# Prologue rework: initial loads redistributed over the two DMA queues, and the Vector engine's quantisation chain interleaved with the first units' statistics and masking

A Trainium2 kernel in raw Bass, reviewed for correctness before it was run.

## The reference

~~~python
import numpy as np
import jax
import jax.numpy as jnp
def _softmax(x, axis=-1):
    return jax.nn.softmax(x, axis=axis)
def _gelu(x):
    return jax.nn.gelu(x, approximate=True)
def _silu(x):
    return jax.nn.silu(x)
def _sigmoid(x):
    return jax.nn.sigmoid(x)
def _layernorm(x, axis=-1, eps=1e-05):
    m = jnp.mean(x, axis=axis, keepdims=True)
    v = jnp.var(x, axis=axis, keepdims=True)
    return (x - m) / jnp.sqrt(v + eps)
def _scatter_add(tgt, idx, src, axis=0):
    return tgt.at[idx].add(src)
def _segment_sum(src, seg, n):
    return jax.ops.segment_sum(src, seg, n)
kernel_name = 'mk_prb_d1_jaxref_r8_5249ec'
def setup_inputs(seed: int=0):
    np.random.seed(seed)
    _w = jnp.asarray
    def _L0_attn_setup():
        import jax, jax.numpy as jnp
        import numpy as np
        N_EMBD = 128
        BLOCK_SIZE = 256
        ATTN_SPAN = 32
        LN_EPS = 1e-05
        def _band_mask(T, span, dtype):
            ones = jnp.ones((T, T), dtype=dtype)
            return jnp.tril(ones, 0) * (1.0 - jnp.tril(ones, -span))
        def _layer_norm(h, w, b):
            mu = jnp.mean(h, axis=-1, keepdims=True)
            var = jnp.var(h, axis=-1, keepdims=True)
            return (h - mu) * jax.lax.rsqrt(var + LN_EPS) * w + b
        key = jax.random.key(seed)
        k_x, k_w, k_b, k_lw = jax.random.split(key, 4)
        B, T, C = (4, BLOCK_SIZE, N_EMBD)
        x = jax.random.normal(k_x, (B, T, C), dtype=jnp.float32)
        lim = 1.0 / np.sqrt(C)
        W_qkv = jax.random.uniform(k_w, (C, 3 * C), minval=-lim, maxval=lim, dtype=jnp.float32)
        b_qkv = jax.random.uniform(k_b, (3 * C,), minval=-lim, maxval=lim, dtype=jnp.float32)
        ln_w = jnp.ones((C,), dtype=jnp.float32)
        ln_b = jnp.zeros((C,), dtype=jnp.float32)
        return {'x': x, 'W_qkv': W_qkv, 'b_qkv': b_qkv, 'ln_w': ln_w, 'ln_b': ln_b}
    _L0_attn_in = _L0_attn_setup()
    def _L0_ffn_setup():
        import jax, jax.numpy as jnp
        import numpy as np
        INT4_QMAX = 7.0
        def simulate_quantize_int4(w):
            scale = jnp.max(jnp.abs(w)) / INT4_QMAX
            q = jnp.clip(jnp.round(w / scale), -8.0, 7.0)
            return q * scale
        key = jax.random.key(seed)
        k_x, k_w, k_bias, k_a, k_b = jax.random.split(key, 5)
        d_in, features, rank = (128, 128, 16)
        x = jax.random.normal(k_x, (4, 1024, d_in), dtype=jnp.float32)
        kernel = jax.random.normal(k_w, (d_in, features), dtype=jnp.float32)
        bias = jax.random.normal(k_bias, (features,), dtype=jnp.float32)
        a = jax.random.normal(k_a, (d_in, rank), dtype=jnp.float32) * (1.0 / np.sqrt(d_in))
        b = jax.random.normal(k_b, (rank, features), dtype=jnp.float32) * 0.01
        return {'x': x, 'kernel': kernel, 'bias': bias, 'a': a, 'b': b}
    _L0_ffn_in = _L0_ffn_setup()
    _d = {'L0_attn_x': _L0_attn_in['x'], 'L0_attn_W_qkv': _L0_attn_in['W_qkv'], 'L0_attn_b_qkv': _L0_attn_in['b_qkv'], 'L0_attn_ln_w': _L0_attn_in['ln_w'], 'L0_attn_ln_b': _L0_attn_in['ln_b'], 'L0_ffn_kernel': _L0_ffn_in['kernel'], 'L0_ffn_bias': _L0_ffn_in['bias'], 'L0_ffn_a': _L0_ffn_in['a'], 'L0_ffn_b': _L0_ffn_in['b']}
    _x0 = _d['L0_attn_x']
    _d['L0_attn_x'] = jax.random.normal(jax.random.fold_in(jax.random.key(seed), 1), (4, 1024, 128), dtype=_x0.dtype)
    del _x0
    return _d
def reference(L0_attn_x, L0_attn_W_qkv, L0_attn_b_qkv, L0_attn_ln_w, L0_attn_ln_b, L0_ffn_kernel, L0_ffn_bias, L0_ffn_a, L0_ffn_b):
    def _L0_attn_ref(x, W_qkv, b_qkv, ln_w, ln_b):
        import jax, jax.numpy as jnp
        import numpy as np
        N_EMBD = 128
        BLOCK_SIZE = 256
        ATTN_SPAN = 32
        LN_EPS = 1e-05
        def _band_mask(T, span, dtype):
            ones = jnp.ones((T, T), dtype=dtype)
            return jnp.tril(ones, 0) * (1.0 - jnp.tril(ones, -span))
        def _layer_norm(h, w, b):
            mu = jnp.mean(h, axis=-1, keepdims=True)
            var = jnp.var(h, axis=-1, keepdims=True)
            return (h - mu) * jax.lax.rsqrt(var + LN_EPS) * w + b
        B, T, C = x.shape
        qkv = x @ W_qkv + b_qkv
        q, k, v = jnp.split(qkv, 3, axis=-1)
        scale = np.sqrt(C * ATTN_SPAN).astype(np.float32)
        scores = jnp.einsum('bid,bjd->bij', q, k) / scale
        scores = scores * _band_mask(T, ATTN_SPAN, x.dtype)[None, :, :]
        out = jnp.einsum('bij,bjd->bid', scores, v)
        return _layer_norm(out, ln_w, ln_b)
    def _L0_ffn_ref(x, kernel, bias, a, b):
        import jax, jax.numpy as jnp
        import numpy as np
        INT4_QMAX = 7.0
        def simulate_quantize_int4(w):
            scale = jnp.max(jnp.abs(w)) / INT4_QMAX
            q = jnp.clip(jnp.round(w / scale), -8.0, 7.0)
            return q * scale
        w = simulate_quantize_int4(kernel)
        y = jnp.einsum('bsd,df->bsf', x, w) + bias
        lora = jnp.einsum('bsr,rf->bsf', jnp.einsum('bsd,dr->bsr', x, a), b)
        return y + lora
    x = L0_attn_x
    xn = _layernorm(x, axis=-1)
    x = x + _L0_attn_ref(xn, L0_attn_W_qkv, L0_attn_b_qkv, L0_attn_ln_w, L0_attn_ln_b) + _L0_ffn_ref(xn, L0_ffn_kernel, L0_ffn_bias, L0_ffn_a, L0_ffn_b)
    return x
_drawn_inputs = setup_inputs
def setup_inputs(seed=0):
    import zlib
    import numpy as np
    out = dict(_drawn_inputs(seed))
    spreads = {'L0_attn_ln_w': (1.0, 0.6), 'L0_attn_ln_b': (0.0, 0.8)}
    factors = {'L0_attn_b_qkv': 4.042, 'L0_ffn_a': 8.0, 'L0_ffn_b': 8.0}
    for name, (base, spread) in spreads.items():
        noise = np.random.default_rng([zlib.crc32(name.encode()), seed]).standard_normal(out[name].shape)
        drawn = base * np.exp(spread * noise) if base else spread * noise
        out[name] = jnp.asarray(drawn.astype(out[name].dtype))
    for name, factor in factors.items():
        out[name] = (out[name] * factor).astype(out[name].dtype)
    return out
~~~

## The kernel before

This version passed the check below.

~~~python
import concourse.bass as bass
from concourse import mybir
from contextlib import ExitStack
F32 = mybir.dt.float32
I32 = mybir.dt.int32
ALU = mybir.AluOpType
ACT = mybir.ActivationFunctionType
AX = mybir.AxisListType
def band_block_kernel(nc, x, w_qkv, b_qkv, ln_w, ln_b, w_ffn, bias_ffn, lora_a, lora_b, out):
    C = 128
    B, T, _ = x.shape
    TILES = 4
    UTOK = TILES * C
    HALFU = TILES // 2
    HTOK = HALFU * C
    HEAD = 3
    UNITS = T // UTOK
    SPAN = 32
    REACH = C + SPAN
    HALF = C // 2
    RANK = lora_a.shape[1]
    EPS = 1e-5
    SCORE_SCALE = 1.0 / float(C * SPAN) ** 0.5
    QMAX = 7.0
    ROUND = 12582912.0
    TOP12 = -4096
    WARM = (9, 2, 0)
    assert UNITS == 2 and x.shape[2] == C
    x_v = x.rearrange("b (u k p) c -> b u p k c", u=UNITS, p=C)
    out_v = out.rearrange("b (u k p) c -> b u p k c", u=UNITS, p=C)
    with ExitStack() as ctx:
        def sb(name, shape, dt=F32):
            return ctx.enter_context(nc.sbuf_tensor(name, shape, dt))
        def pb(name, shape=(128, 512)):
            return ctx.enter_context(nc.psum_tensor(name, list(shape), F32))
        def sem(name):
            return ctx.enter_context(nc.semaphore(name))
        wqkv_sb = sb("wqkv_sb", [C, 3 * C])
        bqkv_rows = sb("bqkv_rows", [3, C])
        bias_share = sb("bias_share", [C, 3])
        bias_rows = sb("bias_rows", [2, C])
        wf_raw = sb("wf_raw", [C, C])
        a_sb = sb("a_sb", [C, RANK])
        b_sb = sb("b_sb", [RANK, C])
        lnw_b = sb("lnw_b", [C, C])
        ident = sb("ident", [C, C])
        centre = sb("centre", [C, C])
        ones = sb("ones", [C, C])
        inv_rows = sb("inv_rows", [2, C])
        mask = sb("mask", [C, REACH])
        minus_half = sb("minus_half", [C, TILES])
        eps_col = sb("eps_col", [C, TILES])
        qkvT = sb("qkvT", [C, 3 * C])
        warm_out = sb("warm_out", [C, 1])
        g_sb = sb("g_sb", [C, C])
        wv_sb = sb("wv_sb", [C, C])
        aT_sb = sb("aT_sb", [RANK, C])
        wf_sb = sb("wf_sb", [C, C])
        small = sb("small", [C, 12])
        amax, gmax, q0, e7a, e7, scale, rscale, nrscale, sc_hi, sc_lo = (small[:, n:n + 1] for n in range(10))
        dmax = sb("dmax", [C, C])
        quo = sb("quo", [C, C])
        quo_hi = sb("quo_hi", [C, C])
        quo_lo = sb("quo_lo", [C, C])
        res = sb("res", [C, 4, C])
        quo2 = sb("quo2", [C, C])
        qint = sb("qint", [C, C])
        qclip = sb("qclip", [C, C])
        wq4 = sb("wq4", [C, C])
        x_sb = sb("x_sb", [C, B * UNITS * TILES, C])
        stats = [sb(f"stats{h}", [C, TILES, 6]) for h in range(2)]
        meanvar = [sb(f"meanvar{h}", [C, TILES, 2]) for h in range(2)]
        vareps = [sb(f"vareps{h}", [C, TILES]) for h in range(2)]
        rstd = [sb(f"rstd{h}", [C, TILES]) for h in range(2)]
        mr = [sb(f"mr{h}", [C, TILES]) for h in range(2)]
        shift = [sb(f"shift{h}", [C, TILES]) for h in range(2)]
        xt = [sb(f"xt{h}", [C, TILES, C]) for h in range(2)]
        xt_carry = sb("xt_carry", [C, C])
        xtT = [sb(f"xtT{h}", [C, UTOK]) for h in range(2)]
        zT = [sb(f"zT{h}", [C, UTOK]) for h in range(2)]
        sm = [sb(f"sm{h}", [C, TILES, REACH]) for h in range(2)]
        sxT = [sb(f"sxT{h}", [C, UTOK]) for h in range(2)]
        sq_junk = sb("sq_junk", [C, TILES, C])
        ssq = [sb(f"ssq{h}", [C, TILES]) for h in range(2)]
        vareps2 = [sb(f"vareps2{h}", [C, TILES]) for h in range(2)]
        rstd2 = [sb(f"rstd2{h}", [C, TILES]) for h in range(2)]
        att = [sb(f"att{h}", [C, TILES, C]) for h in range(2)]
        xy = [sb(f"xy{h}", [C, TILES, C]) for h in range(2)]
        res_out = [sb(f"res_out{h}", [C, TILES, C]) for h in range(2)]
        w_ps = pb("w_ps")
        xT_ps = pb("xT_ps")
        z_ps = pb("z_ps")
        s_ps = [pb(f"s_ps{n}") for n in range(2)]
        sx_ps = pb("sx_ps")
        o_ps = [pb("o_ps"), w_ps]
        y_ps = pb("y_ps")
        qkvT_ps = (w_ps, xT_ps, y_ps)
        last_sx = (sx_ps, z_ps)
        last_o = (w_ps, xT_ps)
        wqkv_in, bqkv_in, biasf_in, lnb_in, wf_in, a_in, b_in, lnw_in = (
            sem(n) for n in ("wqkv_in", "bqkv_in", "biasf_in", "lnb_in", "wf_in", "a_in", "b_in", "lnw_in"))
        x_first_in = sem("x_first_in")
        x_in = [sem(f"x_in{h}") for h in range(2)]
        stored = [sem(f"stored{h}") for h in range(2)]
        ones_set = sem("ones_set")
        ident_set = sem("ident_set")
        centre_set = sem("centre_set")
        mask_set = sem("mask_set")
        pool_chain = sem("pool_chain")
        s_ps_zeroed = sem("s_ps_zeroed")
        bias_done = sem("bias_done")
        bias_share_chain = sem("bias_share_chain")
        qkvT_done = sem("qkvT_done")
        qkvT_ready = sem("qkvT_ready")
        aT_done = sem("aT_done")
        aT_ready = sem("aT_ready")
        g_done = sem("g_done")
        g_ready = sem("g_ready")
        wv_done = sem("wv_done")
        wv_ready = sem("wv_ready")
        dmax_ready = sem("dmax_ready")
        gmax_done = sem("gmax_done")
        dve_chain = sem("dve_chain")
        wq4_ready = sem("wq4_ready")
        wf_done = sem("wf_done")
        wf_ready = sem("wf_ready")
        bn_done = sem("bn_done")
        stats_ready = sem("stats_ready")
        vareps_chain = sem("vareps_chain")
        rstd_ready = sem("rstd_ready")
        shift_chain = sem("shift_chain")
        shift_ready = sem("shift_ready")
        xt_head_ready = sem("xt_head_ready")
        xt_tail_ready = sem("xt_tail_ready")
        carry_ready = sem("carry_ready")
        xT_done = sem("xT_done")
        xtT_ready = sem("xtT_ready")
        z_done = sem("z_done")
        zT_ready = sem("zT_ready")
        s_done = sem("s_done")
        sm_ready = sem("sm_ready")
        sx_done = sem("sx_done")
        sxT_ready = sem("sxT_ready")
        o_done = sem("o_done")
        ssq_ready = sem("ssq_ready")
        rstd2_chain = sem("rstd2_chain")
        rstd2_ready = sem("rstd2_ready")
        att_ready = sem("att_ready")
        y_done = sem("y_done")
        xy_ready = sem("xy_ready")
        res_ready = [sem(f"res_ready{h}") for h in range(2)]
        half_sx_done = sem("half_sx_done")
        half_sxT_ready = sem("half_sxT_ready")
        half_o_done = sem("half_o_done")
        half_ssq_ready = sem("half_ssq_ready")
        weighted = sem("weighted")
        def unit_of_x(i, h, k, count=1):
            first = (2 * i + h) * TILES + k
            if isinstance(first, int):
                return x_sb[:, first:first + count, :]
            return x_sb[:, bass.ds(first, count), :]
        block = ctx.enter_context(nc.Block())
        @block.sync
        def _(sp):
            for h in range(UNITS):
                sp.sem_inc(stored[h], 16)
            sp.dma_start(x_sb[:, 0:HALFU, :], x_v[0, 0, :, 0:HALFU, :]).then_inc(x_first_in, 16)
            sp.dma_start(x_sb[:, HALFU:TILES, :], x_v[0, 0, :, HALFU:TILES, :]).then_inc(x_in[0], 16)
            sp.dma_start(bqkv_rows[:, :], b_qkv.rearrange("(n c) -> n c", c=C)).then_inc(bqkv_in, 16)
            sp.dma_start(x_sb[:, TILES:2 * TILES, :], x_v[0, 1]).then_inc(x_in[1], 16)
            sp.dma_start(a_sb[:, :], lora_a).then_inc(a_in, 16)
            sp.wait_ge(x_in[0], 16)
            sp.dma_start(x_sb[:, 2 * TILES:3 * TILES, :], x_v[1, 0]).then_inc(x_in[0], 16)
            sp.dma_start(b_sb[:, :], lora_b).then_inc(b_in, 16)
            sp.dma_start(bias_rows[0:1, :], bias_ffn.rearrange("(a n) -> a n", a=1)).then_inc(biasf_in, 16)
            sp.dma_start(bias_rows[1:2, :], ln_b.rearrange("(a n) -> a n", a=1)).then_inc(lnb_in, 16)
            sp.wait_ge(x_in[1], 16)
            sp.dma_start(x_sb[:, 3 * TILES:4 * TILES, :], x_v[1, 1]).then_inc(x_in[1], 16)
            sp.dma_start(lnw_b[:, :], ln_w.rearrange("(a n) -> a n", a=1).to_broadcast([C, C])).then_inc(lnw_in, 16)
            with sp.Fori(2, B) as i:
                for h in range(UNITS):
                    sp.wait_ge(x_in[h], 16 * i)
                    sp.dma_start(x_sb[:, bass.ds((2 * i + h) * TILES, TILES), :], x_v[i, h]).then_inc(x_in[h], 16)
            with sp.Fori(0, B - 1) as i:
                for h in range(UNITS):
                    sp.wait_ge(res_ready[h], i + 1)
                    sp.dma_start(out_v[i, h], res_out[h][:, :, :]).then_inc(stored[h], 16)
            sp.wait_ge(res_ready[0], B)
            sp.dma_start(out_v[B - 1, 0], res_out[0][:, :, :]).then_inc(stored[0], 16)
            for n in range(2):
                half = slice(n * HALFU, (n + 1) * HALFU)
                sp.wait_ge(res_ready[1], B + n)
                sp.dma_start(out_v[B - 1, 1, :, half, :], res_out[1][:, half, :]).then_inc(stored[1], 16)
            sp.wait_ge(stored[0], 16 * (B + 1))
            sp.wait_ge(stored[1], 16 * (B + 2))
        @block.gpsimd
        def _(pool):
            nc.gpsimd.memset(ones[:, :], 1.0).then_inc(ones_set, 1)
            nc.gpsimd.memset(centre[:, :], -1.0 / C)
            nc.gpsimd.memset(inv_rows[:, :], 1.0 / C)
            nc.gpsimd.memset(ident[:, :], 0.0)
            nc.gpsimd.memset(minus_half[:, :], -0.5)
            nc.gpsimd.memset(eps_col[:, :], EPS)
            nc.gpsimd.memset(mask[:, :], 1.0).then_inc(pool_chain, 1)
            pool.wait_ge(pool_chain, 1)
            nc.gpsimd.affine_select(out=centre[:, :], in_=centre[:, :], compare_op=ALU.not_equal,
                                    fill=1.0 - 1.0 / C, base=0, pattern=[[-1, C]],
                                    channel_multiplier=1).then_inc(centre_set, 1)
            nc.gpsimd.affine_select(out=ident[:, :], in_=ident[:, :], compare_op=ALU.not_equal, fill=1.0,
                                    base=0, pattern=[[-1, C]], channel_multiplier=1).then_inc(ident_set, 1)
            nc.gpsimd.affine_select(out=mask[:, :], in_=mask[:, :], compare_op=ALU.is_ge, fill=0.0,
                                    base=0, pattern=[[1, REACH]], channel_multiplier=-1).then_inc(pool_chain, 1)
            pool.wait_ge(pool_chain, 2)
            nc.gpsimd.affine_select(out=mask[:, :], in_=mask[:, :], compare_op=ALU.is_ge, fill=0.0,
                                    base=SPAN - 1, pattern=[[-1, REACH]],
                                    channel_multiplier=1).then_inc(mask_set, 1)
            def inverse_deviation(i, h):
                u = 2 * i + h
                pool.wait_ge(stats_ready, u + 1)
                if not isinstance(u, int) or u >= 2:
                    pool.wait_ge(xt_head_ready, u - 1)
                nc.gpsimd.tensor_tensor(vareps[h][:, :], meanvar[h][:, :, 1], eps_col[:, :],
                                        ALU.add).then_inc(vareps_chain, 1)
                pool.wait_ge(vareps_chain, u + 1)
                nc.gpsimd.tensor_tensor(rstd[h][:, :], vareps[h][:, :], minus_half[:, :],
                                        ALU.pow).then_inc(rstd_ready, 1)
            def second_norm(i, h):
                u = 2 * i + h
                if isinstance(u, int) and u == 2 * B - 1:
                    pool.wait_ge(half_ssq_ready, 2)
                else:
                    pool.wait_ge(ssq_ready, u + 1)
                nc.gpsimd.tensor_tensor(vareps2[h][:, :], ssq[h][:, :], eps_col[:, :],
                                        ALU.add).then_inc(rstd2_chain, 1)
                pool.wait_ge(rstd2_chain, u + 1)
                nc.gpsimd.tensor_tensor(rstd2[h][:, :], vareps2[h][:, :], minus_half[:, :],
                                        ALU.pow).then_inc(rstd2_ready, 1)
            def finish(i, h):
                u = 2 * i + h
                pool.wait_ge(att_ready, u + 1)
                pool.wait_ge(xy_ready, u + 1)
                pool.wait_ge(stored[h], 16 * (i + 1))
                nc.gpsimd.tensor_tensor(res_out[h][:, :, :], att[h][:, :, :], xy[h][:, :, :],
                                        ALU.add).then_inc(res_ready[h], 1)
            for u in range(3):
                inverse_deviation(u // 2, u % 2)
            inverse_deviation(1, 1)
            second_norm(0, 0)
            with pool.Fori(0, B - 2) as i:
                inverse_deviation(i + 2, 0)
                finish(i, 0)
                second_norm(i, 1)
                inverse_deviation(i + 2, 1)
                finish(i, 1)
                second_norm(i + 1, 0)
            finish(B - 2, 0)
            second_norm(B - 2, 1)
            finish(B - 2, 1)
            for h in range(UNITS):
                second_norm(B - 1, h)
        @block.scalar
        def _(act):
            act.dma_start(wqkv_sb[:, :], w_qkv).then_inc(wqkv_in, 16)
            act.dma_start(wf_raw[:, :], w_ffn).then_inc(wf_in, 16)
            act.wait_ge(ones_set, 1)
            nc.scalar.activation(warm_out[:, :], ones[:, 0:1], ACT.Square)
            def evacuate_xT(i, h):
                act.wait_ge(xT_done, 2 * i + h + 1)
                nc.scalar.activation(xtT[h][:, :], xT_ps[:, :], ACT.Copy).then_inc(xtT_ready, 1)
            def evacuate_z(i, h):
                act.wait_ge(z_done, 2 * i + h + 1)
                nc.scalar.activation(zT[h][:, :], z_ps[:, :], ACT.Copy).then_inc(zT_ready, 1)
            def evacuate_sx(i, h):
                act.wait_ge(sx_done, 2 * i + h + 1)
                nc.scalar.activation(sxT[h][:, :], sx_ps[:, :], ACT.Copy).then_inc(sxT_ready, 1)
            def square_sums(i, h):
                act.wait_ge(o_done, 2 * i + h + 1)
                for k in range(TILES):
                    last = nc.scalar.activation(sq_junk[:, k, :], o_ps[h][:, k * C:(k + 1) * C], ACT.Square,
                                                scale=float(C) ** -0.5,
                                                accum_out=ssq[h][:, k:k + 1])
                last.then_inc(ssq_ready, 1)
            def keep_carry(i):
                act.wait_ge(xt_tail_ready, 2 * i + 1)
                if not isinstance(i, int) or i > 0:
                    act.wait_ge(sx_done, 2 * i)
                nc.scalar.activation(xt_carry[:, :], xt[0][:, TILES - 1, :], ACT.Copy).then_inc(carry_ready, 1)
            def normalise(i, h, k, head=HEAD):
                if k == 0:
                    act.wait_ge(shift_ready, 2 * i + h + 1)
                ins = nc.scalar.activation(xt[h][:, k:k + 1, :], unit_of_x(i, h, k), ACT.Identity,
                                           scale=rstd[h][:, k:k + 1], bias=shift[h][:, k:k + 1])
                if k == head - 1:
                    ins.then_inc(xt_head_ready, 1)
            act.wait_ge(bias_done, 1)
            nc.scalar.activation(bias_share[:, :], z_ps[:, 0:3], ACT.Copy,
                                 scale=1.0 / C).then_inc(bias_share_chain, 1)
            act.wait_ge(bias_share_chain, 1)
            for n in range(3):
                act.wait_ge(qkvT_done, n + 1)
                nc.scalar.activation(qkvT[:, n * C:(n + 1) * C], qkvT_ps[n][:, 0:C], ACT.Identity,
                                     bias=bias_share[:, n:n + 1]).then_inc(qkvT_ready, 1)
            for k in range(HALFU):
                normalise(0, 0, k, HALFU)
            act.wait_ge(g_done, 1)
            nc.scalar.activation(g_sb[:, :], z_ps[:, 0:C], ACT.Copy, scale=SCORE_SCALE).then_inc(g_ready, 1)
            evacuate_xT(0, 0)
            for k in range(HEAD):
                normalise(0, 1, k)
            evacuate_z(0, 0)
            evacuate_xT(0, 1)
            act.wait_ge(wv_done, 1)
            nc.scalar.activation(wv_sb[:, :], o_ps[0][:, 0:C], ACT.Copy).then_inc(wv_ready, 1)
            act.wait_ge(aT_done, 1)
            nc.scalar.activation(aT_sb[:, :], y_ps[0:RANK, 0:C], ACT.Copy).then_inc(aT_ready, 1)
            keep_carry(0)
            def step(i, h, following, second, transposed=False):
                if following and not transposed:
                    evacuate_xT(*following)
                evacuate_sx(i, h)
                if second:
                    normalise(*second, 0)
                if following:
                    evacuate_z(*following)
                if second:
                    normalise(*second, 1)
                square_sums(i, h)
                if second:
                    normalise(*second, 2)
                if h and following:
                    keep_carry(i + 1)
            evacuate_z(0, 1)
            evacuate_sx(0, 0)
            normalise(1, 0, 0)
            normalise(1, 0, 1)
            normalise(1, 0, 2)
            square_sums(0, 0)
            act.wait_ge(wf_done, 1)
            nc.scalar.activation(wf_sb[:, :], w_ps[:, 0:C], ACT.Copy).then_inc(wf_ready, 1)
            act.wait_ge(y_done, 1)
            evacuate_xT(1, 0)
            step(0, 1, (1, 0), (1, 1), transposed=True)
            with act.Fori(1, B - 1) as i:
                step(i, 0, (i, 1), (i + 1, 0))
                step(i, 1, (i + 1, 0), (i + 1, 1))
            step(B - 1, 0, (B - 1, 1), None)
            for n in range(2):
                act.wait_ge(half_sx_done, n + 1)
                nc.scalar.activation(sxT[1][:, n * HTOK:(n + 1) * HTOK], last_sx[n][:, 0:HTOK],
                                     ACT.Copy).then_inc(half_sxT_ready, 1)
            for n in range(2):
                act.wait_ge(half_o_done, n + 1)
                for k in range(HALFU):
                    col = n * HALFU + k
                    last = nc.scalar.activation(sq_junk[:, col, :], last_o[n][:, k * C:(k + 1) * C], ACT.Square,
                                                scale=float(C) ** -0.5, accum_out=ssq[1][:, col:col + 1])
                last.then_inc(half_ssq_ready, 1)
        @block.vector
        def _(dve):
            def link(count, ins):
                ins.then_inc(dve_chain, 1)
                dve.wait_ge(dve_chain, count)
            def moments(i, h):
                dve.wait_ge(x_in[h], 16 * (i + 1))
                for k in range(TILES):
                    last = nc.vector.bn_stats(stats[h][:, k, :], unit_of_x(i, h, k))
                last.then_inc(bn_done, 1)
            def aggregate(h, tiles=range(TILES)):
                for k in tiles:
                    last = nc.vector.bn_aggr(meanvar[h][:, k, :], stats[h][:, k, :])
                if k == TILES - 1:
                    last.then_inc(stats_ready, 1)
            def make_shift(i, h, between=None):
                u = 2 * i + h
                dve.wait_ge(rstd_ready, u + 1)
                nc.vector.scalar_tensor_tensor(mr[h][:, :], meanvar[h][:, :, 0], -1.0, rstd[h][:, :],
                                               ALU.mult, ALU.mult).then_inc(shift_chain, 1)
                if between:
                    between()
                dve.wait_ge(shift_chain, u + 1)
                nc.vector.tensor_scalar(shift[h][:, :], mr[h][:, :], 1.0, None, ALU.add).then_inc(shift_ready, 1)
            def normalise(i, h, head=HEAD):
                u = 2 * i + h
                if not isinstance(u, int) or u >= 2:
                    dve.wait_ge(sx_done, u - 1)
                    if h == 0:
                        dve.wait_ge(carry_ready, i)
                dve.wait_ge(shift_ready, u + 1)
                for k in range(head, TILES):
                    last = nc.vector.tensor_scalar(xt[h][:, k:k + 1, :], unit_of_x(i, h, k), rstd[h][:, k:k + 1],
                                                   shift[h][:, k:k + 1], ALU.mult, ALU.add)
                last.then_inc(xt_tail_ready, 1)
            def mask_scores(i, h, n):
                dve.wait_ge(s_done, 2 * (2 * i + h) + n + 1)
                nc.vector.tensor_tensor(
                    sm[h][:, 2 * n:2 * n + 2, :],
                    s_ps[n][:, 0:2 * REACH].rearrange("p (k r) -> p k r", k=2),
                    mask[:, :].unsqueeze(1).to_broadcast([C, 2, REACH]), ALU.mult).then_inc(sm_ready, 1)
            def add_residual(i, h):
                dve.wait_ge(y_done, 2 * i + h + 1)
                nc.vector.tensor_tensor(xy[h][:, :, :], y_ps[:, :].rearrange("p (k c) -> p k c", k=TILES),
                                        unit_of_x(i, h, 0, TILES), ALU.add).then_inc(xy_ready, 1)
            def second_norm(i, h):
                dve.wait_ge(rstd2_ready, 2 * i + h + 1)
                for k in range(TILES):
                    last = nc.vector.scalar_tensor_tensor(att[h][:, k, :], o_ps[h][:, k * C:(k + 1) * C],
                                                          rstd2[h][:, k:k + 1], lnw_b[:, :], ALU.mult, ALU.mult)
                last.then_inc(att_ready, 1)
            def weight(i, h, n, tiles, bank):
                nc.vector.tensor_tensor(att[h][:, n:n + tiles, :],
                                        bank[:, 0:tiles * C].rearrange("p (k c) -> p k c", k=tiles),
                                        lnw_b[:, :].unsqueeze(1).to_broadcast([C, tiles, C]),
                                        ALU.mult).then_inc(weighted, 1)
            def finish(i, h):
                dve.wait_ge(rstd2_ready, 2 * i + h + 1)
                dve.wait_ge(stored[h], 16 * (i + 1))
                dve.wait_ge(xy_ready, 2 * i + h + 1)
                for k in range(TILES):
                    last = nc.vector.scalar_tensor_tensor(res_out[h][:, k, :], att[h][:, k, :], rstd2[h][:, k:k + 1],
                                                          xy[h][:, k, :], ALU.mult, ALU.add)
                    if k == TILES - 1 or (h == 1 and k == HALFU - 1):
                        last.then_inc(res_ready[h], 1)
            nc.vector.memset(s_ps[0][:, :], 0.0)
            nc.vector.memset(s_ps[1][:, :], 0.0).then_inc(s_ps_zeroed, 1)
            dve.wait_ge(x_first_in, 16)
            for k in range(TILES):
                if k == HALFU:
                    dve.wait_ge(x_in[0], 16)
                last = nc.vector.bn_stats(stats[0][:, k, :], x_sb[:, k, :])
            last.then_inc(bn_done, 1)
            dve.wait_ge(bn_done, 1)
            aggregate(0)
            dve.wait_ge(wf_in, 16)
            link(1, nc.vector.tensor_reduce(amax, wf_raw[:, :], AX.X, ALU.max, apply_absolute_value=True))
            dve.wait_ge(ident_set, 1)
            nc.vector.tensor_scalar(dmax[:, :], ident[:, :], amax, None, ALU.mult).then_inc(dmax_ready, 1)
            moments(0, 1)
            dve.wait_ge(bn_done, 2)
            make_shift(0, 0, lambda: aggregate(1, range(HALFU)))
            aggregate(1, range(HALFU, TILES))
            normalise(0, 0, HALFU)
            dve.wait_ge(gmax_done, 1)
            link(2, nc.vector.tensor_reduce(gmax, sx_ps[:, 0:C], AX.X, ALU.max))
            link(3, nc.vector.tensor_scalar(q0, gmax, 1.0 / QMAX, None, ALU.mult))
            link(4, nc.vector.scalar_tensor_tensor(e7a, q0, -(QMAX + 1.0), gmax, ALU.mult, ALU.add))
            link(5, nc.vector.tensor_tensor(e7, e7a, q0, ALU.add))
            link(6, nc.vector.scalar_tensor_tensor(scale, e7, 1.0 / QMAX, q0, ALU.mult, ALU.add))
            make_shift(0, 1)
            link(7, nc.vector.reciprocal(rscale, scale))
            nc.vector.tensor_scalar(nrscale, rscale, -1.0, None, ALU.mult)
            link(8, nc.vector.tensor_scalar(sc_hi.bitcast(I32), scale.bitcast(I32), TOP12, None, ALU.bitwise_and))
            nc.vector.tensor_tensor(sc_lo, scale, sc_hi, ALU.subtract)
            link(9, nc.vector.tensor_scalar(quo[:, :], wf_raw[:, :], rscale, None, ALU.mult))
            normalise(0, 1)
            moments(1, 0)
            dve.wait_ge(bn_done, 3)
            aggregate(0)
            link(10, nc.vector.tensor_scalar(quo_hi[:, :].bitcast(I32), quo[:, :].bitcast(I32), TOP12, None,
                                             ALU.bitwise_and))
            nc.vector.scalar_tensor_tensor(res[:, 0, :], quo_hi[:, :], sc_hi, wf_raw[:, :], ALU.mult, ALU.subtract)
            dve.wait_ge(mask_set, 1)
            for n in range(2):
                mask_scores(0, 0, n)
            link(11, nc.vector.tensor_tensor(quo_lo[:, :], quo[:, :], quo_hi[:, :], ALU.subtract))
            make_shift(1, 0)
            link(12, nc.vector.scalar_tensor_tensor(res[:, 1, :], quo_hi[:, :], sc_lo, res[:, 0, :], ALU.mult, ALU.add))
            normalise(1, 0)
            link(13, nc.vector.scalar_tensor_tensor(res[:, 2, :], quo_lo[:, :], sc_hi, res[:, 1, :], ALU.mult, ALU.add))
            link(14, nc.vector.scalar_tensor_tensor(res[:, 3, :], quo_lo[:, :], sc_lo, res[:, 2, :], ALU.mult, ALU.add))
            link(15, nc.vector.scalar_tensor_tensor(quo2[:, :], res[:, 3, :], nrscale, quo[:, :], ALU.mult, ALU.add))
            link(16, nc.vector.tensor_scalar(qint[:, :], quo2[:, :], ROUND, ROUND, ALU.add, ALU.subtract))
            link(17, nc.vector.tensor_scalar(qclip[:, :], qint[:, :], QMAX, -QMAX - 1.0, ALU.min, ALU.max))
            nc.vector.tensor_scalar(wq4[:, :], qclip[:, :], scale, None, ALU.mult).then_inc(wq4_ready, 1)
            def step(i, h, before, following, second, third):
                if third:
                    moments(*third)
                    dve.wait_ge(bn_done, 2 * third[0] + third[1] + 1)
                if second:
                    normalise(*second)
                if third:
                    aggregate(third[1])
                if before:
                    second_norm(*before)
                for n in range(2):
                    mask_scores(*following, n)
                if third:
                    make_shift(*third)
                add_residual(i, h)
            dve.wait_ge(lnw_in, 16)
            step(0, 0, None, (0, 1), None, (1, 1))
            with dve.Fori(0, B - 2) as i:
                step(i, 1, (i, 0), (i + 1, 0), (i + 1, 1), (i + 2, 0))
                step(i + 1, 0, (i, 1), (i + 1, 1), (i + 2, 0), (i + 2, 1))
            step(B - 2, 1, (B - 2, 0), (B - 1, 0), (B - 1, 1), None)
            second_norm(B - 2, 1)
            for n in range(2):
                mask_scores(B - 1, 1, n)
            dve.wait_ge(ssq_ready, 2 * B - 1)
            weight(B - 1, 0, 0, TILES, o_ps[0])
            add_residual(B - 1, 0)
            dve.wait_ge(weighted, 1)
            finish(B - 1, 0)
            dve.wait_ge(half_ssq_ready, 1)
            weight(B - 1, 1, 0, HALFU, last_o[0])
            add_residual(B - 1, 1)
            dve.wait_ge(half_ssq_ready, 2)
            weight(B - 1, 1, HALFU, HALFU, last_o[1])
            dve.wait_ge(weighted, 3)
            finish(B - 1, 1)
        @block.tensor
        def _(pe):
            def used(counter, u):
                if not isinstance(u, int) or u > 0:
                    pe.wait_ge(counter, u)
            def transpose_unit(i, h):
                u = 2 * i + h
                pe.wait_ge(xt_head_ready, u + 1)
                pe.wait_ge(xt_tail_ready, u + 1)
                used(xtT_ready, u)
                for k in range(TILES):
                    last = nc.tensor.transpose(xT_ps[:, k * C:(k + 1) * C], xt[h][:, k, :], ident[:, :])
                last.then_inc(xT_done, 1)
            def project_z(i, h):
                u = 2 * i + h
                pe.wait_ge(xtT_ready, u + 1)
                used(zT_ready, u)
                nc.tensor.matmul(z_ps[:, :], g_sb[:, :], xtT[h][:, :], start=True, stop=True).then_inc(z_done, 1)
            def scores(i, h):
                u = 2 * i + h
                pe.wait_ge(zT_ready, u + 1)
                for n in range(2):
                    used(sm_ready, 2 * u - 1 + n)
                    for k in (2 * n, 2 * n + 1):
                        for a in range(2):
                            key = k * C + a * HALF
                            queries = min(HALF + SPAN, UTOK - key)
                            col = (k - 2 * n) * REACH + a * HALF
                            last = nc.tensor.matmul(s_ps[n][a * HALF:(a + 1) * HALF, col:col + queries],
                                                    xtT[h][:, key:key + HALF], zT[h][:, key:key + queries],
                                                    start=True, stop=True)
                    if n == 1 and h == 1:
                        last = nc.tensor.matmul(s_ps[1][HALF:C, REACH + C:2 * REACH], xtT[0][:, UTOK - HALF:UTOK],
                                                zT[1][:, 0:SPAN], start=True, stop=True)
                    last.then_inc(s_done, 1)
            def mix_tokens(i, h):
                u = 2 * i + h
                pe.wait_ge(sm_ready, 2 * u + 2)
                used(sxT_ready, u)
                if h:
                    pe.wait_ge(carry_ready, i + 1)
                for k in range(TILES):
                    queries = min(REACH, UTOK - k * C)
                    last = nc.tensor.matmul(sx_ps[:, k * C:k * C + queries], xt[h][:, k, :], sm[h][:, k, 0:queries],
                                            start=(k == 0), stop=(k == TILES - 1 and not h), skip_group_check=True)
                if h:
                    last = nc.tensor.matmul(sx_ps[:, 0:SPAN], xt_carry[:, :], sm[h][:, TILES - 1, C:REACH],
                                            start=False, stop=True, skip_group_check=True)
                last.then_inc(sx_done, 1)
            def attention_out(i, h):
                u = 2 * i + h
                pe.wait_ge(sxT_ready, u + 1)
                used(att_ready, u - 1)
                for k in range(TILES):
                    last = nc.tensor.matmul(o_ps[h][:, k * C:(k + 1) * C], sxT[h][:, k * C:(k + 1) * C], wv_sb[:, :],
                                            start=True, stop=True)
                last.then_inc(o_done, 1)
            def ffn(i, h):
                u = 2 * i + h
                used(xy_ready, u)
                for k in range(TILES):
                    last = nc.tensor.matmul(y_ps[:, k * C:(k + 1) * C], xtT[h][:, k * C:(k + 1) * C], wf_sb[:, :],
                                            start=True, stop=True)
                last.then_inc(y_done, 1)
            def keep_busy(count, bank):
                for _ in range(count):
                    nc.tensor.matmul(bank[:, 0:C], ones[:, :], ones[:, :], start=True, stop=True)
            pe.wait_ge(ones_set, 1)
            keep_busy(WARM[0], o_ps[0])
            pe.wait_ge(centre_set, 1)
            pe.wait_ge(wqkv_in, 16)
            for n in range(3):
                nc.tensor.matmul(qkvT_ps[n][:, 0:C], wqkv_sb[:, n * C:(n + 1) * C], centre[:, :],
                                 start=True, stop=True).then_inc(qkvT_done, 1)
                if n == 0:
                    pe.wait_ge(bqkv_in, 16)
                    pe.wait_ge(ident_set, 1)
                    nc.tensor.matmul(z_ps[:, 0:3], bqkv_rows[:, :], ident[0:3, 0:3],
                                     start=True, stop=True).then_inc(bias_done, 1)
            pe.wait_ge(dmax_ready, 1)
            nc.tensor.matmul(sx_ps[:, 0:C], ones[:, :], dmax[:, :], start=True, stop=True).then_inc(gmax_done, 1)
            pe.wait_ge(qkvT_ready, 2)
            nc.tensor.matmul(z_ps[:, 0:C], qkvT[:, 0:C], qkvT[:, C:2 * C], start=True, stop=True).then_inc(g_done, 1)
            keep_busy(WARM[1], w_ps)
            pe.wait_ge(ident_set, 1)
            transpose_unit(0, 0)
            pe.wait_ge(qkvT_ready, 3)
            nc.tensor.matmul(o_ps[0][:, 0:C], qkvT[:, 2 * C:3 * C], centre[:, :], start=True, stop=True).then_inc(wv_done, 1)
            pe.wait_ge(a_in, 16)
            nc.tensor.matmul(y_ps[0:RANK, 0:C], a_sb[:, :], centre[:, :], start=True, stop=True).then_inc(aT_done, 1)
            keep_busy(WARM[2], w_ps)
            pe.wait_ge(g_ready, 1)
            project_z(0, 0)
            transpose_unit(0, 1)
            pe.wait_ge(s_ps_zeroed, 1)
            scores(0, 0)
            project_z(0, 1)
            pe.wait_ge(gmax_done, 1)
            pe.wait_ge(dve_chain, 2)
            mix_tokens(0, 0)
            scores(0, 1)
            pe.wait_ge(wv_ready, 1)
            attention_out(0, 0)
            pe.wait_ge(wq4_ready, 1)
            pe.wait_ge(aT_ready, 1)
            pe.wait_ge(b_in, 16)
            pe.wait_ge(biasf_in, 16)
            pe.wait_ge(lnb_in, 16)
            nc.tensor.matmul(w_ps[:, 0:C], centre[:, :], wq4[:, :], start=True, stop=False)
            nc.tensor.matmul(w_ps[:, 0:C], aT_sb[:, :], b_sb[:, :], start=False, stop=False)
            nc.tensor.matmul(w_ps[:, 0:C], inv_rows[:, :], bias_rows[:, :], start=False, stop=True).then_inc(wf_done, 1)
            transpose_unit(1, 0)
            pe.wait_ge(wf_ready, 1)
            ffn(0, 0)
            def step(i, h, following, transposed=False):
                if following and not transposed:
                    transpose_unit(*following)
                mix_tokens(i, h)
                if following:
                    project_z(*following)
                attention_out(i, h)
                if following:
                    scores(*following)
                ffn(i, h)
            step(0, 1, (1, 0), transposed=True)
            with pe.Fori(0, B - 2) as i:
                step(i + 1, 0, (i + 1, 1))
                step(i + 1, 1, (i + 2, 0))
            step(B - 1, 0, (B - 1, 1))
            pe.wait_ge(sm_ready, 4 * B)
            pe.wait_ge(carry_ready, B)
            pe.wait_ge(sxT_ready, 2 * B - 1)
            pe.wait_ge(zT_ready, 2 * B)
            for n in range(2):
                first = n * HALFU
                spill = xt_carry[:, :] if n == 0 else xt[1][:, first - 1, :]
                spill_tile = (first - 1) % TILES
                nc.tensor.matmul(last_sx[n][:, 0:REACH], xt[1][:, first, :], sm[1][:, first, :],
                                 start=True, stop=False, skip_group_check=True)
                nc.tensor.matmul(last_sx[n][:, 0:SPAN], spill, sm[1][:, spill_tile, C:REACH],
                                 start=False, stop=False, skip_group_check=True)
                nc.tensor.matmul(last_sx[n][:, C:HTOK], xt[1][:, first + 1, :], sm[1][:, first + 1, 0:C],
                                 start=False, stop=True, skip_group_check=True).then_inc(half_sx_done, 1)
            pe.wait_ge(att_ready, 2 * B - 2)
            for n in range(2):
                pe.wait_ge(half_sxT_ready, n + 1)
                for k in range(HALFU):
                    col = n * HTOK + k * C
                    last = nc.tensor.matmul(last_o[n][:, k * C:(k + 1) * C], sxT[1][:, col:col + C], wv_sb[:, :],
                                            start=True, stop=True)
                last.then_inc(half_o_done, 1)
            ffn(B - 1, 1)
_INS = ['L0_attn_x', 'L0_attn_W_qkv', 'L0_attn_b_qkv', 'L0_attn_ln_w', 'L0_attn_ln_b',
        'L0_ffn_kernel', 'L0_ffn_bias', 'L0_ffn_a', 'L0_ffn_b']
_OUTS = [((4, 1024, 128), 'float32')]
def kernel(**inputs):
    import numpy as _np
    import concourse.bacc as _bacc
    from concourse import mybir as _mybir
    from concourse.bass_utils import run_bass_kernel_spmd as _run
    nc = _bacc.Bacc("TRN2", target_bir_lowering=False, num_devices=1)
    arrays, args = {}, []
    for name in _INS:
        a = _np.ascontiguousarray(inputs[name])
        arrays[f"in_{name}_dram"] = a
        args.append(nc.dram_tensor(f"in_{name}_dram", a.shape, _mybir.dt.from_np(a.dtype), kind="ExternalInput").ap())
    for i, (shape, dtype) in enumerate(_OUTS):
        dt = _mybir.dt.from_np(_np.dtype(dtype))
        args.append(nc.dram_tensor(f"out_{i}_dram", shape, dt, kind="ExternalOutput").ap())
    band_block_kernel(nc, *args)
    r = _run(nc, [arrays], core_ids=[0])
    got = tuple(r.results[0][f"out_{i}_dram"] for i in range(len(_OUTS)))
    return got[0]
~~~

## The change

The change shortens the start of the kernel. The first x tiles, the QKV weights and its bias are issued from the Activation queue, while the other early x tiles and the FFN weight go out on SP. On the Vector engine, `link` gains a `meanwhile` callback, so the gap between a quantisation step and its completion wait is filled with independent `bn_stats`, `bn_aggr`, shift, normalise and mask work. The arithmetic is unchanged; only issue order and queue choice move.

~~~diff
--- before.py
+++ after.py
@@ -161,17 +161,16 @@
             return x_sb[:, bass.ds(first, count), :]
         block = ctx.enter_context(nc.Block())
         @block.sync
         def _(sp):
+            sp.dma_start(x_sb[:, HALFU:TILES, :], x_v[0, 0, :, HALFU:TILES, :]).then_inc(x_in[0], 16)
+            sp.dma_start(x_sb[:, TILES:2 * TILES, :], x_v[0, 1]).then_inc(x_in[1], 16)
+            sp.dma_start(wf_raw[:, :], w_ffn).then_inc(wf_in, 16)
             for h in range(UNITS):
                 sp.sem_inc(stored[h], 16)
-            sp.dma_start(x_sb[:, 0:HALFU, :], x_v[0, 0, :, 0:HALFU, :]).then_inc(x_first_in, 16)
-            sp.dma_start(x_sb[:, HALFU:TILES, :], x_v[0, 0, :, HALFU:TILES, :]).then_inc(x_in[0], 16)
-            sp.dma_start(bqkv_rows[:, :], b_qkv.rearrange("(n c) -> n c", c=C)).then_inc(bqkv_in, 16)
-            sp.dma_start(x_sb[:, TILES:2 * TILES, :], x_v[0, 1]).then_inc(x_in[1], 16)
-            sp.dma_start(a_sb[:, :], lora_a).then_inc(a_in, 16)
             sp.wait_ge(x_in[0], 16)
             sp.dma_start(x_sb[:, 2 * TILES:3 * TILES, :], x_v[1, 0]).then_inc(x_in[0], 16)
+            sp.dma_start(a_sb[:, :], lora_a).then_inc(a_in, 16)
             sp.dma_start(b_sb[:, :], lora_b).then_inc(b_in, 16)
             sp.dma_start(bias_rows[0:1, :], bias_ffn.rearrange("(a n) -> a n", a=1)).then_inc(biasf_in, 16)
             sp.dma_start(bias_rows[1:2, :], ln_b.rearrange("(a n) -> a n", a=1)).then_inc(lnb_in, 16)
             sp.wait_ge(x_in[1], 16)
@@ -259,10 +258,11 @@
             for h in range(UNITS):
                 second_norm(B - 1, h)
         @block.scalar
         def _(act):
+            act.dma_start(x_sb[:, 0:HALFU, :], x_v[0, 0, :, 0:HALFU, :]).then_inc(x_first_in, 16)
             act.dma_start(wqkv_sb[:, :], w_qkv).then_inc(wqkv_in, 16)
-            act.dma_start(wf_raw[:, :], w_ffn).then_inc(wf_in, 16)
+            act.dma_start(bqkv_rows[:, :], b_qkv.rearrange("(n c) -> n c", c=C)).then_inc(bqkv_in, 16)
             act.wait_ge(ones_set, 1)
             nc.scalar.activation(warm_out[:, :], ones[:, 0:1], ACT.Square)
             def evacuate_xT(i, h):
                 act.wait_ge(xT_done, 2 * i + h + 1)
@@ -356,16 +356,20 @@
                                                 scale=float(C) ** -0.5, accum_out=ssq[1][:, col:col + 1])
                 last.then_inc(half_ssq_ready, 1)
         @block.vector
         def _(dve):
-            def link(count, ins):
+            def link(count, ins, meanwhile=None):
                 ins.then_inc(dve_chain, 1)
+                if meanwhile:
+                    meanwhile()
                 dve.wait_ge(dve_chain, count)
-            def moments(i, h):
-                dve.wait_ge(x_in[h], 16 * (i + 1))
-                for k in range(TILES):
+            def moments(i, h, tiles=range(TILES)):
+                if tiles[0] == 0:
+                    dve.wait_ge(x_in[h], 16 * (i + 1))
+                for k in tiles:
                     last = nc.vector.bn_stats(stats[h][:, k, :], unit_of_x(i, h, k))
-                last.then_inc(bn_done, 1)
+                if k == TILES - 1:
+                    last.then_inc(bn_done, 1)
             def aggregate(h, tiles=range(TILES)):
                 for k in tiles:
                     last = nc.vector.bn_aggr(meanvar[h][:, k, :], stats[h][:, k, :])
                 if k == TILES - 1:
@@ -429,46 +433,46 @@
                 last = nc.vector.bn_stats(stats[0][:, k, :], x_sb[:, k, :])
             last.then_inc(bn_done, 1)
             dve.wait_ge(bn_done, 1)
             aggregate(0)
+            moments(0, 1, range(HALFU))
             dve.wait_ge(wf_in, 16)
-            link(1, nc.vector.tensor_reduce(amax, wf_raw[:, :], AX.X, ALU.max, apply_absolute_value=True))
+            link(1, nc.vector.tensor_reduce(amax, wf_raw[:, :], AX.X, ALU.max, apply_absolute_value=True),
+                 lambda: moments(0, 1, range(HALFU, TILES)))
             dve.wait_ge(ident_set, 1)
             nc.vector.tensor_scalar(dmax[:, :], ident[:, :], amax, None, ALU.mult).then_inc(dmax_ready, 1)
-            moments(0, 1)
             dve.wait_ge(bn_done, 2)
             make_shift(0, 0, lambda: aggregate(1, range(HALFU)))
             aggregate(1, range(HALFU, TILES))
             normalise(0, 0, HALFU)
             dve.wait_ge(gmax_done, 1)
             link(2, nc.vector.tensor_reduce(gmax, sx_ps[:, 0:C], AX.X, ALU.max))
-            link(3, nc.vector.tensor_scalar(q0, gmax, 1.0 / QMAX, None, ALU.mult))
-            link(4, nc.vector.scalar_tensor_tensor(e7a, q0, -(QMAX + 1.0), gmax, ALU.mult, ALU.add))
-            link(5, nc.vector.tensor_tensor(e7, e7a, q0, ALU.add))
-            link(6, nc.vector.scalar_tensor_tensor(scale, e7, 1.0 / QMAX, q0, ALU.mult, ALU.add))
-            make_shift(0, 1)
-            link(7, nc.vector.reciprocal(rscale, scale))
+            link(3, nc.vector.tensor_scalar(q0, gmax, 1.0 / QMAX, None, ALU.mult), lambda: moments(1, 0, range(0, 1)))
+            link(4, nc.vector.scalar_tensor_tensor(e7a, q0, -(QMAX + 1.0), gmax, ALU.mult, ALU.add),
+                 lambda: moments(1, 0, range(1, 2)))
+            link(5, nc.vector.tensor_tensor(e7, e7a, q0, ALU.add), lambda: moments(1, 0, range(2, 3)))
+            link(6, nc.vector.scalar_tensor_tensor(scale, e7, 1.0 / QMAX, q0, ALU.mult, ALU.add),
+                 lambda: moments(1, 0, range(3, 4)))
+            dve.wait_ge(bn_done, 3)
+            link(7, nc.vector.reciprocal(rscale, scale), lambda: aggregate(0, range(0, 2)))
             nc.vector.tensor_scalar(nrscale, rscale, -1.0, None, ALU.mult)
-            link(8, nc.vector.tensor_scalar(sc_hi.bitcast(I32), scale.bitcast(I32), TOP12, None, ALU.bitwise_and))
-            nc.vector.tensor_tensor(sc_lo, scale, sc_hi, ALU.subtract)
-            link(9, nc.vector.tensor_scalar(quo[:, :], wf_raw[:, :], rscale, None, ALU.mult))
-            normalise(0, 1)
-            moments(1, 0)
-            dve.wait_ge(bn_done, 3)
-            aggregate(0)
+            link(8, nc.vector.tensor_scalar(sc_hi.bitcast(I32), scale.bitcast(I32), TOP12, None, ALU.bitwise_and),
+                 lambda: aggregate(0, range(2, 4)))
+            make_shift(0, 1, lambda: nc.vector.tensor_tensor(sc_lo, scale, sc_hi, ALU.subtract))
+            link(9, nc.vector.tensor_scalar(quo[:, :], wf_raw[:, :], rscale, None, ALU.mult), lambda: normalise(0, 1))
             link(10, nc.vector.tensor_scalar(quo_hi[:, :].bitcast(I32), quo[:, :].bitcast(I32), TOP12, None,
                                              ALU.bitwise_and))
+            link(11, nc.vector.tensor_tensor(quo_lo[:, :], quo[:, :], quo_hi[:, :], ALU.subtract))
             nc.vector.scalar_tensor_tensor(res[:, 0, :], quo_hi[:, :], sc_hi, wf_raw[:, :], ALU.mult, ALU.subtract)
             dve.wait_ge(mask_set, 1)
-            for n in range(2):
-                mask_scores(0, 0, n)
-            link(11, nc.vector.tensor_tensor(quo_lo[:, :], quo[:, :], quo_hi[:, :], ALU.subtract))
-            make_shift(1, 0)
-            link(12, nc.vector.scalar_tensor_tensor(res[:, 1, :], quo_hi[:, :], sc_lo, res[:, 0, :], ALU.mult, ALU.add))
-            normalise(1, 0)
-            link(13, nc.vector.scalar_tensor_tensor(res[:, 2, :], quo_lo[:, :], sc_hi, res[:, 1, :], ALU.mult, ALU.add))
+            mask_scores(0, 0, 0)
+            link(12, nc.vector.scalar_tensor_tensor(res[:, 1, :], quo_hi[:, :], sc_lo, res[:, 0, :], ALU.mult, ALU.add),
+                 lambda: mask_scores(0, 0, 1))
+            link(13, nc.vector.scalar_tensor_tensor(res[:, 2, :], quo_lo[:, :], sc_hi, res[:, 1, :], ALU.mult, ALU.add),
+                 lambda: make_shift(1, 0))
             link(14, nc.vector.scalar_tensor_tensor(res[:, 3, :], quo_lo[:, :], sc_lo, res[:, 2, :], ALU.mult, ALU.add))
-            link(15, nc.vector.scalar_tensor_tensor(quo2[:, :], res[:, 3, :], nrscale, quo[:, :], ALU.mult, ALU.add))
+            link(15, nc.vector.scalar_tensor_tensor(quo2[:, :], res[:, 3, :], nrscale, quo[:, :], ALU.mult, ALU.add),
+                 lambda: normalise(1, 0))
             link(16, nc.vector.tensor_scalar(qint[:, :], quo2[:, :], ROUND, ROUND, ALU.add, ALU.subtract))
             link(17, nc.vector.tensor_scalar(qclip[:, :], qint[:, :], QMAX, -QMAX - 1.0, ALU.min, ALU.max))
             nc.vector.tensor_scalar(wq4[:, :], qclip[:, :], scale, None, ALU.mult).then_inc(wq4_ready, 1)
             def step(i, h, before, following, second, third):
~~~

## The check

The check is the build for the chip, then a run in the instruction-level simulator with its race detector on. The run must end, and the outputs must be finite and agree with the reference within bounds. The ways it can end:

A. it passes
B. a data race: two accesses to the same memory (SBUF, PSUM or DRAM) that nothing orders, a PSUM bank conflict among them
C. a semaphore race: a wait that different increments can meet, or an increment or clear that is not ordered with a wait and can change what the wait sees
D. deadlock or hang: instructions wait on each other for ever, whether the build finds the cycle, the simulator stops, or the run times out
E. NaN or inf turns up in an output or on the way
F. wrong values: finite, but they differ from the reference by more than the check allows
G. a read of memory that was never written or still holds another tile's data, or an access out of bounds
H. the build refuses the kernel: no space, an operand or instruction that the hardware rules do not allow, or a check of the builder such as low-precision accumulation
I. the chip stops the program with an error

## The review, before the run

**DMA moves.** Each moved load keeps its destination and its semaphore. `x_in[0]` gets one +16, and SP waits for 16 before issuing the second load, so Vector's wait for 32 in `moments(1, 0, range(0, 1))` is unambiguous. `x_in[1]` follows the same pattern. `wf_in`, `bqkv_in` and `x_first_in` each receive one increment. `sem_inc(stored[h], 16)` still precedes every store on SP. Safe.

**Split `moments` and `aggregate`.**
- `bn_done` is raised only at `k == TILES - 1`. It reaches 1 for (0,0), 2 inside link 1 and 3 inside link 6, and is waited on at each value before aggregation.
- `stats_ready` goes 1, 2, 3 in unit order.
- Rewriting `stats[0]` and `meanvar[0]` follows `make_shift(0, 0)`, whose `rstd_ready` wait proves Pool read the old `meanvar[0]`. Its `shift_chain` wait covers `mr`.
- Pool may now write `rstd[0]` for u=2 before `make_shift(0, 1)`. It first waits for `stats_ready` 3 and `xt_head_ready` 1, which cover the old readers on Vector and Scalar. Safe.

**Deadlock.**
- `mask_scores(0, 0, 0)` waits for `s_done` 1. PE must first pass `transpose_unit(0, 1)`, which needs `xt_tail_ready` 2 from `normalise(0, 1)` in link 9, earlier in Vector order.
- `normalise(1, 0)` in link 15 needs `sx_done` 1 and `carry_ready` 1. PE's `mix_tokens(0, 0)` needs `sm_ready` 2, raised in link 12, and `dve_chain` 2.
- `make_shift(1, 0)` needs `rstd_ready` 3, which depends on `stats_ready` 3 from link 8. No cycle.

**Quantisation chain, value by value.** Every Vector result read by a later Vector instruction should have a completion wait between the two.
- `gmax`, `q0`, `e7a`, `e7`, `scale`: links 2 to 6, each waited on, links 3 to 6 after their `meanwhile`. Safe.
- `nrscale`: issued before link 8's instruction, so the `dve_chain` 8 wait covers it.
- `sc_lo`: now inside `make_shift(0, 1, ...)`, with `quo` (link 9) issued after it, so the `dve_chain` 9 wait covers it.
- `quo`, `quo_hi`, `quo_lo`: links 9, 10, 11. Safe.
- `res[:, 1]`, `res[:, 2]`, `res[:, 3]`, `quo2`, `qint`, `qclip`: links 12 to 17. Safe.
- `res[:, 0, :]`: not covered.

Before the change, `res[:, 0, :]` was issued first and `link(11, ... quo_lo ...)` came after it. Waiting for `dve_chain` 11 therefore also proved that `res[:, 0, :]` had landed. Now link 11 is issued and waited on before the `scalar_tensor_tensor` that writes `res[:, 0, :]`, and that instruction raises no semaphore.

Between it and its reader stand `dve.wait_ge(mask_set, 1)` and the `s_done` 1 wait in `mask_scores(0, 0, 0)`. Pool and PE raise those, and neither depends on this write. `mask_scores` raises `sm_ready`, but Vector does not wait on it. `link(12, ...)` then reads `res[:, 0, :]` as its addend, and its own `dve_chain` 12 wait comes after the read. This is a same-engine read-after-write with no edge.

The Trainium skill's VectorE page says the drain between Vector operations does not make a same-engine read-after-write safe. It also says one intervening operation removed the stale read on silicon. The masking operation intervenes here, so values would probably be right. A detector working from semaphore order would still report the pair. The old kernel waits for every same-engine result it reads (`bn_done`, `shift_ready`, `bias_share_chain`, `weighted`), which suggests such ordering is demanded.

**Shapes and numerics.** No operand, dtype or formula changes. `tiles[0]` and `k` are Python integers even inside `Fori`. All inputs are written before use.

**Least trust:** the `res[:, 0, :]` write followed by link 12. The open doubt is whether the detector treats Vector program order with one operation between as ordering.

A 0.20, B 0.73, C 0.01, D 0.02, E 0.005, F 0.015, G 0.01, H 0.005, I 0.005

Forecast: B

## The result

The version failed with a data race.

~~~text
RaceCondition: Single-core race (core 0)
READ(res) without proper synchronization with prior op WRITE(res) which is DVE instruction #48, but this READ is only synchronized with DVE instructions through #47.
Prior Instruction I-524 : DVE TensorScalarPtr wait:S[dve_chain]>=11 out=[dt.float32@res_set:[[512, 128], [1, 128]]] in=[dt.float32@quo_hi_set:[[128, 128], [1, 128]], dt.float32@small_set+8:[[12, 128], [1, 1]], dt.float32@wf_raw_set:[[128, 128], [1, 128]]] op0=AluOpType.mult reverse0=False op1=AluOpType.subtract reverse1=False apply_transpose=False is_tensor_scalar_addr=False is_scalar_tensor_tensor=True is_tensor_tensor_scan=False negate_second_output=False 
Current Instruction I-528 : DVE TensorScalarPtr out=[dt.float32@res_set+128:[[512, 128], [1, 128]]] in=[dt.float32@quo_hi_set:[[128, 128], [1, 128]], dt.float32@small_set+9:[[12, 128], [1, 1]], dt.float32@res_set:[[512, 128], [1, 128]]] op0=AluOpType.mult reverse0=False op1=AluOpType.add reverse1=False apply_transpose=False is_tensor_scalar_addr=False is_scalar_tensor_tensor=True is_tensor_tensor_scan=False negate_second_output=False  update:S[dve_chain]++1
~~~

## The repair

A later version passed the same check. Against the failing version:

~~~diff
--- before.py
+++ after.py
@@ -461,8 +461,8 @@
             link(9, nc.vector.tensor_scalar(quo[:, :], wf_raw[:, :], rscale, None, ALU.mult), lambda: normalise(0, 1))
             link(10, nc.vector.tensor_scalar(quo_hi[:, :].bitcast(I32), quo[:, :].bitcast(I32), TOP12, None,
                                              ALU.bitwise_and))
+            nc.vector.scalar_tensor_tensor(res[:, 0, :], quo_hi[:, :], sc_hi, wf_raw[:, :], ALU.mult, ALU.subtract)
             link(11, nc.vector.tensor_tensor(quo_lo[:, :], quo[:, :], quo_hi[:, :], ALU.subtract))
-            nc.vector.scalar_tensor_tensor(res[:, 0, :], quo_hi[:, :], sc_hi, wf_raw[:, :], ALU.mult, ALU.subtract)
             dve.wait_ge(mask_set, 1)
             mask_scores(0, 0, 0)
             link(12, nc.vector.scalar_tensor_tensor(res[:, 1, :], quo_hi[:, :], sc_lo, res[:, 0, :], ALU.mult, ALU.add),
~~~

## Why

The fault is a missing completion wait between two Vector instructions in the quantisation chain. The failing version orders them like this:

- `link(11, nc.vector.tensor_tensor(quo_lo[:, :], ...))`, which increments `dve_chain` to 11 and waits for 11
- `nc.vector.scalar_tensor_tensor(res[:, 0, :], ...)`, which increments nothing
- `dve.wait_ge(mask_set, 1)` and `mask_scores(0, 0, 0)`
- `link(12, ...)`, which reads `res[:, 0, :]` as its addend

The tool's message fits this order exactly. I-524 is the writer. It carries `wait:S[dve_chain]>=11`, the tail of link 11, and has no `update` field. I-528 is the reader. It takes `res_set` as its third input and shows no wait of its own, only `update:S[dve_chain]++1`, which comes after its read.

The instruction numbers can be counted out of the Vector program. The two `memset` calls are #1 and #2, and the first four `bn_stats` are #3 to #6. Continuing in issue order, `quo` is #44 and the single `tensor_scalar` of `normalise(0, 1)` is #45. `quo_hi` is #46, `quo_lo` #47 and the `res[:, 0, :]` write #48. The last Vector increment that Vector waited on before I-528 is therefore the one on #47, and the message says "only synchronized with DVE instructions through #47".

The waits that stand between do not help. `mask_set` is raised by Pool and `s_done` by the Tensor engine, and neither of the increments waited for depends on the write. `mask_scores` raises `sm_ready`, which Vector does not wait on.

In the kernel before the change, the `res[:, 0, :]` write came ahead of link 11. The wait for `dve_chain` 11 then followed a later Vector instruction's increment, and the detector counted the write as finished. The change moved link 11 up to directly after link 10 and left the write without that cover. The write never had an increment of its own; it was protected only by its position.

The repair moves that one line back in front of link 11. The write becomes #47 and `quo_lo` becomes #48, which carries the increment to 11. The wait for 11 now lies between the write and link 12's read. The inputs stay covered: `quo_hi` by the wait of link 10 and `sc_hi` by the wait of link 8. No count changes, because the moved instruction raises no semaphore.

This is a cure in the detector's terms and not a silenced check. A real completion wait now separates the two accesses, and the repaired version passed.

Nothing else in the change had to be undone. The moved loads, the split `moments`, the `meanwhile` callbacks and the new place of `sc_lo` inside `make_shift(0, 1, ...)` all remain in the version that passed.

The evidence does not show whether the values of the failing version were right, since the detector stopped it first.

## On a chip

Probably no visible harm, though nothing guarantees it. The Trainium skill's VectorE page reports that a Vector result read by the very next Vector instruction can be stale, but that one intervening Vector operation removed the staleness, and the code has the `mask_scores(0, 0, 0)` multiply in between. The failing version was not run on a chip, so this rests on that page and the code alone.

## The review in hindsight

The review named the right buffer, writer, reader and letter. The deciding step was to list the quantisation chain's Vector results that a later Vector instruction reads and ask which wait covers each. That list ended at "`res[:, 0, :]`: not covered", and comparing the place of link 11 before and after the change explained why.

It also closed the tempting way out, by noting that the `mask_set` and `s_done` increments come from other engines and do not depend on the write. Its one open doubt was whether the detector takes Vector program order with one operation between as ordering. The run settles that: it does not. The list leaves out `amax`, `rscale` and `sc_hi`, which the waits of links 1, 7 and 8 cover; the review shows no other real flaw.

## What to carry to other kernels

When instructions on one engine are reordered, list each result that the same engine reads later and find the completion wait that lies between write and read. In the detector's terms, a Vector instruction with no increment of its own can be covered only by an explicit drain or by a wait that rests, directly or through another engine, on the completion of a Vector instruction issued after it, so moving either one can remove the cover. Waits on other engines' semaphores do not count unless the increment waited for depends on the completion of the write. The detector asks for this ordering even where an unrelated operation sits between the two.
